# A change to a kernel

A Trainium2 kernel in raw Bass. Each change is traced through the code before it is run; then its result is given, and at the end why.

## The inputs

The reference program's inputs, by name, type and shape:

~~~text
x: float32 [8, 256, 160]
ctx_2048: float32 [8, 512, 256]
fside_S_0: float32 [256]
L0_xattn_Wq: float32 [160, 160]
L0_xattn_Wk: float32 [256, 160]
L0_xattn_Wv: float32 [256, 160]
L0_xattn_Wk_ip: float32 [256, 160]
L0_xattn_Wv_ip: float32 [256, 160]
L0_xattn_Wout: float32 [160, 160]
L0_xattn_bout: float32 [160]
L1_xattn_Wq: float32 [160, 160]
L1_xattn_Wk: float32 [160, 256]
L1_xattn_Wv: float32 [160, 256]
L1_xattn_Wk_ip: float32 [160, 256]
L1_xattn_Wv_ip: float32 [160, 256]
L1_xattn_Wo: float32 [160, 160]
L1_xattn_bo: float32 [160]
~~~

## The kernel

This version passes the check below. Parts that the changes do not touch are left out, as marked.

~~~python
from contextlib import ExitStack
import concourse.bass as bass
from concourse import mybir
F32 = mybir.dt.float32
BF16 = mybir.dt.bfloat16
ACT = mybir.ActivationFunctionType
ALU = mybir.AluOpType
AX = mybir.AxisListType.X
B, S, C, CD, L, T = 8, 256, 160, 256, 512, 77
H = 20
D = C // H
SCALE = float(D) ** -0.5
SEM_SCALE = 0.5
P = 128
LAYERS = 2
ITEMS = LAYERS * B
HG = 4
NG = H // HG
QT = S // P
KC = L // P
PARTS = 3
STACK = PARTS * PARTS * D
MROW = 96
MR = 2 * PARTS
KROWS = MROW + MR
RING = 10
FUSED = 4
VW = 32
IPC = 9
class Signal:
    def __init__(self, sem, per, unit=1):
        self.sem, self.per, self.unit = sem, per, unit
    def start(self, eng):
        eng.sem_inc(self.sem, self.per * self.unit)
    def at(self, turn, count):
        return turn * (self.per * self.unit) + (self.per + count) * self.unit
def build(nc, xT, ctxT, mask, wk_text, wk_ip, wv_text, wv_ip, wq, wo, bo,
          ident, key_kind, value_ones, den_pick, first_rows, out):
    k_stack = nc.dram_tensor("k_stack", (LAYERS, B, PARTS, PARTS, D * H, L), BF16, kind="Internal").ap()
    q_stack = nc.dram_tensor("q_stack", (LAYERS, B, PARTS, PARTS, D * H, S), BF16, kind="Internal").ap()
    sem_q_dram = nc.dram_tensor("sem_q_dram", (B, P, QT, L - T), F32, kind="Internal").ap()
    sem_k_dram = nc.dram_tensor("sem_k_dram", (B, P, PARTS, KC * S), BF16, kind="Internal").ap()
    sem_k32_dram = nc.dram_tensor("sem_k32_dram", (B, P, KC * S), F32, kind="Internal").ap()
    x1_dram = nc.dram_tensor("x1_dram", (B, C, S), F32, kind="Internal").ap()
    CT = C - P
    with ExitStack() as ctx:
        def sb(name, shape, dt=F32):
            return ctx.enter_context(nc.sbuf_tensor(name, shape, dt))
        def sem(name):
            return ctx.enter_context(nc.semaphore(name))
# ... lines 51 to 61 left out
        mask_sb = sb("mask_sb", [P, LAYERS, QT])
        ctx_sb = sb("ctx_sb", [P, 2, L])
        x_sb = sb("x_sb", [P, 2, S])
        kt32 = sb("kt32", [P, 2, T])
        qt32 = sb("qt32", [P, 2, S])
        gram = sb("gram", [T, L])
        e_txt = sb("e_txt", [P, QT, T])
        p_txt = sb("p_txt", [P, QT, T])
        pT_txt = sb("pT_txt", [T, S])
        stat = sb("stat", [P, 4, QT])
        ks = sb("ks", [P, NG, HG, L], BF16)
        qs = sb("qs", [P, NG, HG, S], BF16)
        vals = sb("vals", [P, LAYERS, B, KC + 1, C])
        vtile = sb("vtile", [P, NG, KC, HG, VW])
# ... lines 76 to 82 stand in the diff
        mrow = sb("mrow", [MR * HG, S], BF16)
        pv_sb = sb("pv_sb", [P, S])
        inv = sb("inv", [P, QT, HG, 2])
        inv_wide = sb("inv_wide", [P, QT, HG, VW])
        sem_k32 = sb("sem_k32", [P, KC * S])
        hs = sb("hs", [P, NG, S])
        res = sb("res", [P, 2, S])
        y_sb = sb("y_sb", [P, 2, S])
        q_parts = sb("q_parts", [P, PARTS, 2 * S], BF16)
        q_rest = sb("q_rest", [P, 2 * S])
        UNITS = ["k0", "krem", "q", "k1", "s0", "s1"]
        flat = probs[:, :, :].rearrange("p a b -> p (a b)")
        half = PARTS * L // 2
# ... lines 96 to 101 stand in the diff
        misc = ctx.enter_context(nc.psum_tensor("misc", [P, 512], F32))
        pbank = [sc[0][:, 0, :], sc[0][:, 1, :], sc[1][:, 0, :], sc[1][:, 1, :],
# ... lines 104 to 111 stand in the diff
        waited_dve = sem("waited_dve")
        ctx_in = Signal(sem("ctx_in"), 2, 16)
        x_in = Signal(sem("x_in"), 2, 16)
        products = Signal(sem("products"), 16)
        act_prep = Signal(sem("act_prep"), 20)
        dve_prep = Signal(sem("dve_prep"), 13)
        split_done = Signal(sem("split_done"), 12)
        unit_stored = [Signal(sem(f"stored_{u}"), k, 16) for u, k in zip(UNITS, (3, 6, 6, 3, 1, 1))]
        sem_q_stored = Signal(sem("sem_q_stored"), 1, 16)
        sem_k32_stored = Signal(sem("sem_k32_stored"), 1, 16)
        prep_signals = [ctx_in, x_in, products, act_prep, dve_prep, split_done, sem_q_stored, sem_k32_stored, *unit_stored]
        kq_in = [Signal(sem(f"kq_in{g}"), 2, 16) for g in range(NG)]
        a_ready = Signal(sem("a_ready"), 2 * H)
        a_taken = Signal(sem("a_taken"), 2 * H)
        m_split = Signal(sem("m_split"), 4 * NG)
        m_turned = Signal(sem("m_turned"), NG)
        m_row_out = Signal(sem("m_row_out"), NG)
        m_row_in = Signal(sem("m_row_in"), HG * NG, 16)
        s_ready = Signal(sem("s_ready"), H)
        probs_ready = Signal(sem("probs_ready"), H)
# ... lines 132 to 144 left out
        y_ready = Signal(sem("y_ready"), 2)
# ... lines 146 to 148 left out
        q1_rest = Signal(sem("q1_rest"), 1)
# ... lines 150 to 155 left out
        dma_signals = [ctx_in, x_in, *unit_stored, sem_q_stored, sem_k32_stored, *kq_in, m_row_in, sem_q_in, sem_k_in,
                       res_in, y_stored, q1_stored]
        N_WEIGHTS = 6 + 5 * LAYERS
        pe_job = {n: i + 1 for i, n in enumerate(
            ["k0", "krem", "q", "k1", "gram", "v0", "v1", "v2",
             "txt", "v3", "v4", "pT", "semq0", "semq1", "s0", "s1"])}
        act_job = {n: i + 1 for i, n in enumerate(
            ["k0_32", "k0_hi", "krem_32", "krem_hi", "q_32", "q_hi", "k1_hi", "gram", "v0", "v1", "v2",
             "e0", "e1", "v3", "v4", "pT", "s0_32", "s0_hi", "s1_32", "s1_hi"])}
        dve_job = {n: i + 1 for i, n in enumerate(
            ["k0_r", "krem_r", "q_r", "k1_r", "max", "nmax", "rsum", "p0", "p1", "semq0", "semq1",
             "s0_r", "s1_r"])}
        block = ctx.enter_context(nc.Block())
        def passes(item):
            def run(eng):
                for layer in range(LAYERS):
# ... lines 172 to 175 left out
                    item(n0 + B - 1, layer)
            return run
        def q1_here(n, layer):
            return (layer == 0 and not (isinstance(n, int) and n == 0)) or (isinstance(n, int) and n == B)
        def made(layer, j):
            return (2, 1, 4, 3)[j] if layer == 0 else j + 1
        def y_here(n):
            return not (isinstance(n, int) and n == 0)
        @block.sync
        def _(sp):
# ... lines 186 to 209 left out
            const(mask_sb[:, 0, :], mask)
            def store_batch(b, load_next):
                for u, name in enumerate(UNITS):
                    if name == "s0":
                        if load_next:
# ... lines 215 to 221 stand in the diff
                    if name in ("s0", "s1"):
# ... lines 223 to 229 stand in the diff
                            dst = k_stack[int(name[1]), b, r, :, 0:P, :]
                            sp.dma_start(dst.rearrange("i c k -> c i k"), src).then_inc(done, 16)
                        elif name == "krem":
                            for layer in range(LAYERS):
                                dst = k_stack[layer, b, r, :, P:C, :]
                                sp.dma_start(dst.rearrange("i c k -> c i k"),
                                             src[layer * CT:(layer + 1) * CT]).then_inc(done, 16)
                        else:
                            dst = q_stack[0, b, :, r, 0:P, :]
# ... lines 239 to 255 stand in the diff
                sp.dma_start(qs[0:STACK, g, :, :], q_stack[layer, b].rearrange(
                    "j i (d h) k -> (j i d) h k", d=D)[:, HG * g:HG * g + HG, :]).then_inc(kq_in[g].sem, 16)
            def load_sem_q(n, b):
                sp.dma_start(sem_q[:, :, :], sem_q_dram[b]).then_inc(sem_q_in.sem, 16)
            def m_rows(n, g):
# ... lines 261 to 270 stand in the diff
                edge = isinstance(n, int)
                last_of_layer = edge and b == B - 1
                nxt = None if edge and n == ITEMS - 1 else ((1, 0) if last_of_layer else (layer, b + 1))
                for g in range(NG):
                    if g == 0 and layer == 0:
# ... lines 276 to 278 left out
                        sp.dma_start(sem_k32[:, :], sem_k32_dram[b]).then_inc(sem_k_in.sem, 16)
                    if g >= 1 and nxt is not None:
                        sp.wait_ge(s_ready.sem, s_ready.at(n, HG * g))
                        if g == 1 and nxt[0] == 1:
                            sp.wait_ge(q1_stored.sem, q1_stored.at(nxt[1], 6))
                        load_kq(*nxt, g - 1)
# ... lines 285 to 293 stand in the diff
                        src = xT if layer == 0 else x1_dram
                        sp.dma_start(res[:, 0, :], src[b, 0:P, :]).then_inc(res_in.sem, 16)
                        sp.dma_start(res[0:CT, 1, :], src[b, P:C, :]).then_inc(res_in.sem, 16)
# ... lines 297 to 313 stand in the diff
                sp.dma_start(dst[0:P, :], y_sb[:, 0, :]).then_inc(y_stored.sem, 16)
                sp.dma_start(dst[P:C, :], y_sb[0:CT, 1, :]).then_inc(y_stored.sem, 16)
            passes(item)(sp)
            store_y(ITEMS - 1, 1)
            sp.wait_ge(y_stored.sem, y_stored.at(ITEMS - 1, 2))
        @block.gpsimd
# ... lines 320 to 330 stand in the diff
                    pool.wait_ge(unit_stored[u].sem, unit_stored[u].at(b, 0))
                    pool.sem_inc(waited_pool, 1)
# ... lines 333 to 336 left out
            def place_values(n, layer, b, g):
# ... lines 338 to 342 left out
                pool.tensor_copy(vtile[:, g, 0:1, :, 0:D], v(0, 1))
                pool.tensor_copy(vtile[:, g, :, :, IPC:IPC + D], v(1, KC + 1)).then_inc(v_placed.sem, 1)
# ... lines 345 to 362 left out
            def widen(n, layer, g):
# ... lines 364 to 366 left out
                shape = (P, QT, HG, IPC)
                pool.tensor_copy(inv_wide[:, :, :, 0:IPC], inv[:, :, :, 0:1].broadcast_to(shape))
                pool.tensor_tensor(inv_wide[:, :, :, IPC:2 * IPC], inv[:, :, :, 1:2].broadcast_to(shape),
                                   mask_sb[:, layer, :].rearrange("p (t a b) -> p t a b", a=1, b=1)
                                   .broadcast_to(shape), ALU.mult).then_inc(inv_widened.sem, 1)
# ... lines 372 to 378 stand in the diff
            def item(n, layer):
                b = n - layer * B
                edge = isinstance(n, int)
                last_of_layer = edge and b == B - 1
                nxt = None if edge and n == ITEMS - 1 else ((1, 0) if last_of_layer else (layer, b + 1))
                for g in range(NG):
                    if g < NG - 1:
                        split_max(n, g + 1)
                    elif nxt is not None:
                        split_max(n + 1, 0)
                    if g == 0:
                        if not (edge and n == 0):
                            pool.wait_ge(pv_ready.sem, pv_ready.at(n, 0))
                        place_values(n, layer, b, NG - 1)
                    if g >= 2 and nxt is not None:
                        pool.wait_ge(pv_ready.sem, pv_ready.at(n, g - 1))
                        place_values(n + 1, *nxt, g - 2)
                    if g == NG - 1 and nxt is not None:
                        pool.wait_ge(pv_ready.sem, pv_ready.at(n, NG - 1))
                        place_values(n + 1, *nxt, NG - 2)
                    if g > 0:
# ... lines 400 to 406 stand in the diff
                        pool.tensor_copy(q_parts[:, 1, :], q_rest[:, :]).then_inc(q1_split.sem, 1)
                        pool.wait_ge(q1_split.sem, q1_split.at(n - 1, 1))
# ... lines 409 to 411 left out
            widen(ITEMS - 1, 1, NG - 1)
        @block.tensor
        def _(pe):
# ... lines 415 to 417 left out
            def free_bank(b, name):
                last = {"k0": ("a", "e1", 0), "krem": ("a", "v3", 0), "q": ("a", "v4", 0), "k1": ("a", "pT", 0),
                        "gram": ("d", "semq0", 0), "v0": ("d", "semq1", 0), "v1": ("d", "s0_r", 0),
                        "v2": ("d", "s1_r", 0), "txt": ("d", "k0_r", 1), "v3": ("d", "krem_r", 1),
                        "v4": ("d", "q_r", 1), "pT": ("d", "k1_r", 1), "semq0": ("a", "gram", 1),
                        "semq1": ("a", "v0", 1), "s0": ("a", "v1", 1), "s1": ("a", "v2", 1)}[name]
                sig, jobs = (act_prep, act_job) if last[0] == "a" else (dve_prep, dve_job)
                pe.wait_ge(sig.sem, sig.at(b, jobs[last[1]] - (0 if last[2] else sig.per)))
            def done(mm):
                mm.then_inc(products.sem, 1)
            pe.wait_ge(gram_zeroed, 1)
            with pe.Fori(0, B) as b:
                def keys(name, cols):
                    o = pbank[(pe_job[name] - 1) % 8]
                    free_bank(b, name)
                    for w, ks_ in ((wkt, slice(0, T)), (wki, slice(T, L))):
# ... lines 434 to 460 left out
                free_bank(b, "gram")
                for a in range(2):
                    mm = pe.matmul(pbank[4][0:T, T:L], ctx_sb[:, a, 0:T], ctx_sb[:, a, T:L],
# ... lines 464 to 468 left out
                pe.wait_ge(act_prep.sem, act_prep.at(b, act_job["q_32"]))
                for t in range(QT):
                    pe.matmul(pbank[0][:, t * T:(t + 1) * T], qt32[:, 0, t * P:(t + 1) * P], kt32[:, 0, :],
                              start=True, stop=False)
                    mm = pe.matmul(pbank[0][:, t * T:(t + 1) * T], qt32[0:CT, 1, t * P:(t + 1) * P],
# ... lines 474 to 477 left out
                free_bank(b, "pT")
                pe.wait_ge(dve_prep.sem, dve_prep.at(b, dve_job["p1"]))
                for t in range(QT):
                    mm = pe.transpose(pbank[3][0:T, t * P:(t + 1) * P], p_txt[:, t, :], id_f[:, :])
                done(mm)
                pe.wait_ge(act_prep.sem, act_prep.at(b, act_job["pT"]))
                for t in range(QT):
                    free_bank(b, f"semq{t}")
                    done(pe.matmul(pbank[4 + t][:, 0:L - T], pT_txt[:, t * P:(t + 1) * P], gram[:, T:L],
                                   start=True, stop=True))
                for h in range(2):
                    free_bank(b, f"s{h}")
                    for c in range(2):
                        k = 2 * h + c
# ... lines 492 to 499 stand in the diff
                    pe.wait_ge(kq_in[g].sem, kq_in[g].at(n, 2))
                j, t = divmod(i, QT)
                pe.wait_ge(a_taken.sem, a_taken.at(n, 2 * HG * g + i - 1))
                pe.matmul(bank[t][:, :], qs[0:MROW, g, j, t * P:(t + 1) * P], ks[0:MROW, g, j, :],
                          start=True, stop=True).then_inc(a_ready.sem, 1)
            def by_key(n, layer, g, j):
                h = HG * g + j
                o = sc[j % 2]
                here = layer == 0 and j % 2 == 0
                if made(layer, j) == 1:
                    pe.wait_ge(m_row_in.sem, m_row_in.at(n, HG * (g + 1)))
                if g == 0 and here and j == 0:
                    pe.wait_ge(sem_k_in.sem, sem_k_in.at(n, 2))
                if layer == 0 and j % 2:
                    pe.wait_ge(s_added.sem, s_added.at(n, 2 * g + j // 2))
                else:
                    pe.wait_ge(probs_ready.sem, probs_ready.at(n, h - 1))
                for half_ in range(2):
                    for c in range(2):
                        k = 2 * half_ + c
                        mm = pe.matmul(o[:, half_, c * S:(c + 1) * S], ks[0:KROWS, g, j, k * P:(k + 1) * P],
                                       qs[0:KROWS, g, j, :], start=(not here or c == 0), stop=not here,
                                       skip_group_check=here)
                    if here:
                        for i in range(PARTS):
                            mm = pe.matmul(o[:, half_, :], id_b[:, :], sem_k[:, i, half_ * L:(half_ + 1) * L],
                                           start=False, stop=(i == PARTS - 1), skip_group_check=True)
                mm.then_inc(s_ready.sem, 1)
            def times_values(n, g, chunks):
# ... lines 529 to 532 left out
                for c in chunks:
                    for j in range(HG):
                        mm = pe.matmul(pv_bank[VW * j:VW * (j + 1), 0:S], vtile[:, g, c, j, :],
                                       probs[:, (HG * g + j) % RING, c * S:(c + 1) * S],
                                       start=(c == 0), stop=(c == KC - 1))
                if KC - 1 in chunks:
                    mm.then_inc(pv_ready.sem, 1)
            def denominators(n, g):
                pe.wait_ge(pv_copied.sem, pv_copied.at(n, g + 1))
                for t in range(QT):
                    mm = pe.matmul(pv_bank[:, S + t * 2 * HG:S + (t + 1) * 2 * HG], pv_sb[:, t * P:(t + 1) * P],
                                   pick_sb[:, :], start=True, stop=True)
                mm.then_inc(den_ready.sem, 1)
            def turn_inverses(n, g):
                pe.wait_ge(inv_widened.sem, inv_widened.at(n, g + 1))
                for t in range(QT):
                    mm = pe.transpose(pv_bank[:, S + t * P:S + (t + 1) * P],
                                      inv_wide[:, t, :, :].rearrange("p h r -> p (h r)"), id_f[:, :])
                mm.then_inc(scale_ready.sem, 1)
            def turn_max(n, g):
                pe.wait_ge(m_split.sem, m_split.at(n, 4 * (g + 1)))
                pe.wait_ge(m_row_out.sem, m_row_out.at(n, g))
                for t in range(QT):
                    mm = pe.transpose(misc[0:MR * HG, :].bitcast(BF16)[:, t * P:(t + 1) * P],
                                      mpart[:, t, :, :, :].rearrange("p a b c -> p (a b c)"), id_b[:, :])
                mm.then_inc(m_turned.sem, 1)
# ... lines 559 to 565 stand in the diff
                    mm = pe.matmul(misc[0:c1 - c0, m * S:(m + 1) * S], wo_sb[:, layer, g, c0:c1],
                                   hs[:, g, :], start=(g == 0), stop=(g == NG - 1))
                if 2 * NG - 1 in steps:
# ... lines 569 to 575 stand in the diff
                    mm = pe.matmul(o, wq_sb[0:CT, 1, 1, m * P:(m + 1) * P], y_sb[0:CT, 1, :],
                                   start=False, stop=True)
                mm.then_inc(q1_mm.sem, 1)
# ... lines 579 to 584 stand in the diff
                final = edge and n == ITEMS - 1
                heads = (1, 0, 3, 2) if layer == 0 else (0, 1, 2, 3)
                for g in range(NG):
                    ahead = (n, g + 2) if g + 2 < NG else (None if final else (n + 1, g + 2 - NG))
                    before = (n, g - 1) if g > 0 else (None if edge and n == 0 else (n - 1, NG - 1))
                    def a(i):
                        if ahead is not None:
                            by_query(*ahead, i)
# ... lines 593 to 641 stand in the diff
            denominators(n, NG - 1)
            turn_inverses(n, NG - 1)
            pe.wait_ge(hs_ready.sem, hs_ready.at(n, NG))
            for m, (c0, c1) in enumerate(((0, P), (P, C))):
                for g in range(NG):
                    mm = pe.matmul(misc[0:c1 - c0, m * S:(m + 1) * S], wo_sb[:, 1, g, c0:c1],
# ... lines 648 to 650 left out
        def _(act):
# ... lines 652 to 655 left out
            with act.Fori(0, B) as b:
                def bank_of(name):
                    return pbank[(pe_job[name] - 1) % 8]
                def copy(name, dst, src, **kw):
                    return act.activation(dst, src, kw.pop("func", ACT.Copy), **kw).then_inc(act_prep.sem, 1)
                def high_part(u):
                    act.wait_ge(unit_stored[u].sem, unit_stored[u].at(b, 0))
                    copy("hi", parts[u][:, 0, :], bank_of(UNITS[u]))
                def values(i):
                    act.wait_ge(products.sem, products.at(b, pe_job[f"v{i}"]))
                    keep = {"scale": rows_sb[:, i:i + 1]} if i < 2 else {}
                    copy("v", vals[:, :, bass.ds(b, 1), i, :].rearrange("p l a c -> p (l a) c"),
                         bank_of(f"v{i}")[:, 0:LAYERS * C].rearrange("p (l c) -> p l c", l=LAYERS), **keep)
                act.wait_ge(products.sem, products.at(b, pe_job["k0"]))
                copy("k32", kt32[:, 0, :], bank_of("k0")[:, 0:T])
                high_part(0)
                act.wait_ge(products.sem, products.at(b, pe_job["krem"]))
                copy("k32", kt32[0:CT, 1, :], bank_of("krem")[0:CT, 0:T])
                high_part(1)
                act.wait_ge(products.sem, products.at(b, pe_job["q"]))
                copy("q32", qt32[:, :, :].rearrange("p a s -> p (a s)"), bank_of("q"))
# ... lines 677 to 679 left out
                act.wait_ge(products.sem, products.at(b, pe_job["gram"]))
                copy("gram", gram[:, T:L], bank_of("gram")[0:T, T:L], scale=SEM_SCALE)
                for i in range(3):
                    values(i)
                act.wait_ge(dve_prep.sem, dve_prep.at(b, dve_job["nmax"]))
                for t in range(QT):
                    copy("e", e_txt[:, t, :], bank_of("txt")[:, t * T:(t + 1) * T], func=ACT.Exp,
# ... lines 687 to 689 left out
                act.wait_ge(products.sem, products.at(b, pe_job["pT"]))
                copy("pT", pT_txt[:, :], bank_of("pT")[0:T, 0:S])
# ... lines 692 to 700 stand in the diff
                h = HG * g + j
                if layer == 0 and j % 2:
# ... lines 703 to 709 left out
            def take_m_rows(n, g):
                act.wait_ge(m_turned.sem, m_turned.at(n, g + 1))
                act.wait_ge(m_row_in.sem, m_row_in.at(n, HG * g))
                act.activation(mrow[:, :], misc[0:MR * HG, :].bitcast(BF16)[:, 0:S], ACT.Copy)\
                    .then_inc(m_row_out.sem, 1)
            def copy_pv(n, g):
                act.wait_ge(pv_ready.sem, pv_ready.at(n, g + 1))
                act.wait_ge(hs_ready.sem, hs_ready.at(n, g))
                act.activation(pv_sb[:, :], pv_bank[:, 0:S], ACT.Copy).then_inc(pv_copied.sem, 1)
            take_m_rows(0, 0)
            def item(n, layer):
# ... lines 721 to 738 stand in the diff
            passes(item)(act)
            copy_pv(ITEMS - 1, NG - 1)
        @block.vector
# ... lines 742 to 747 stand in the diff
                    return pbank[(pe_job[name] - 1) % 8]
                def take_rest(u):
                    name = UNITS[u]
                    dve.wait_ge(act_prep.sem, act_prep.at(b, act_job[name + "_hi"]))
                    dve.wait_ge(split_done.sem, split_done.at(b, 2 * u + 2 - split_done.per))
                    dve.tensor_tensor(rest[u], bank_of(name), parts[u][:, 0, :], ALU.subtract)\
                        .then_inc(dve_prep.sem, 1)
# ... lines 755 to 757 left out
                dve.tensor_reduce(stat[:, 0, :], bank_of("txt")[:, 0:QT * T].rearrange("p (t k) -> p t k", t=QT),
                                  AX, ALU.max).then_inc(dve_prep.sem, 1)
                dve.wait_ge(dve_prep.sem, dve_prep.at(b, dve_job["max"]))
                dve.tensor_scalar(stat[:, 1, :], stat[:, 0, :], -SCALE, None, ALU.mult).then_inc(dve_prep.sem, 1)
                dve.wait_ge(act_prep.sem, act_prep.at(b, act_job["e1"]))
                dve.reciprocal(stat[:, 3, :], stat[:, 2, :]).then_inc(dve_prep.sem, 1)
                dve.wait_ge(dve_prep.sem, dve_prep.at(b, dve_job["rsum"]))
                for t in range(QT):
                    dve.tensor_scalar(p_txt[:, t, :], e_txt[:, t, :], stat[:, 3, t:t + 1], None, ALU.mult)\
                        .then_inc(dve_prep.sem, 1)
# ... lines 768 to 774 stand in the diff
                j, t = divmod(i, QT)
                if layer == 0 and g == 0 and i == 0:
# ... lines 777 to 779 left out
                dve.tensor_reduce(mx[:, g, t, 0, j:j + 1], bank[t][:, 0:T], AX, ALU.max)
# ... lines 781 to 787 stand in the diff
                    dve.tensor_reduce(mx[:, g, t, 1, j:j + 1], bank[t][:, T:L], AX, ALU.max)\
                        .then_inc(a_taken.sem, 1)
            def invert(n, g):
                dve.wait_ge(den_ready.sem, den_ready.at(n, g + 1))
                dve.wait_ge(inv_widened.sem, inv_widened.at(n, g))
                dve.reciprocal(inv[:, :, :, :].rearrange("p t h k -> p (t h k)"),
                               pv_bank[:, S:S + QT * 2 * HG]).then_inc(inv_ready.sem, 1)
            def normalise(n, g):
                dve.wait_ge(scale_ready.sem, scale_ready.at(n, g + 1))
                dve.tensor_tensor(hs[:, g, :], pv_sb[:, :], pv_bank[:, S:2 * S], ALU.mult)\
# ... lines 798 to 803 stand in the diff
                dve.wait_ge(pv_ready.sem, pv_ready.at(n, (h - RING) // HG + 1))
                dve.tensor_tensor(probs[:, h % RING, :], sc[1][:, :, :].rearrange("p a b -> p (a b)"),
                                  sem_k32[:, :], ALU.add).then_inc(s_added.sem, 1)
            def finish(n, layer):
                dve.wait_ge(y_mm.sem, y_mm.at(n, 1))
                dve.wait_ge(res_in.sem, res_in.at(n, 2))
                dve.wait_ge(y_stored.sem, y_stored.at(n, 0))
                for m, rows in enumerate((P, CT)):
# ... lines 812 to 817 stand in the diff
            def item(n, layer):
                edge = isinstance(n, int)
                final = edge and n == ITEMS - 1
                next_layer = 1 if edge and n == B - 1 else layer
                for g in range(NG):
                    ahead = (n, layer, g + 2) if g + 2 < NG else (None if final else (n + 1, next_layer, g + 2 - NG))
                    before = (n, g - 1) if g > 0 else (None if edge and n == 0 else (n - 1, NG - 1))
                    def a(*which):
                        for i in which:
                            if ahead is not None:
                                maxima(*ahead, i)
                    a(0)
                    if layer == 0:
                        add_semantic(n, g, 1)
# ... lines 832 to 846 stand in the diff
                            .then_inc(q1_rest.sem, 1)
            passes(item)(dve)
            invert(ITEMS - 1, NG - 1)
            normalise(ITEMS - 1, NG - 1)
            finish(ITEMS - 1, 1)
def kernel(x, ctx_2048, fside_S_0, L0_xattn_Wq, L0_xattn_Wk, L0_xattn_Wv, L0_xattn_Wk_ip, L0_xattn_Wv_ip,
           L0_xattn_Wout, L0_xattn_bout, L1_xattn_Wq, L1_xattn_Wk, L1_xattn_Wv, L1_xattn_Wk_ip,
           L1_xattn_Wv_ip, L1_xattn_Wo, L1_xattn_bo):
    import numpy as np
    import concourse.bacc as bacc
    from concourse.bass_utils import run_bass_kernel_spmd
    f = np.float32
    def dims_first(w):
        return np.asarray(w).reshape(w.shape[0], H, D).transpose(0, 2, 1).reshape(w.shape[0], C)
    def side_by_side(w0, w1):
        w0, w1 = dims_first(w0), dims_first(w1)
        pad = np.zeros((CD, 3 * P - 2 * C), f)
        return np.concatenate([w0[:, :P], w1[:, :P], w0[:, P:], w1[:, P:], pad], axis=1)
    def by_value_rows(w):
        rows = np.zeros((NG, HG, VW, C), f)
        w = np.asarray(w).reshape(NG, HG, D, C)
# ... lines 868 to 870 left out
    wq = np.zeros((LAYERS, C, 2 * P), f)
    wq[0, :, :C] = dims_first(L0_xattn_Wq)
    wq[1, :, :C] = dims_first(np.asarray(L1_xattn_Wq).T)
    kind = np.zeros((MR, L), f)
    kind[:PARTS, :T] = -1
    kind[PARTS:, T:] = -1
    ones = np.zeros((P, KC, VW), f)
    ones[:T, 0, D] = 1
    ones[T:, 0, IPC + D] = 1
    ones[:, 1:, IPC + D] = 1
    den_pick = np.zeros((P, HG, 2), f)
# ... lines 882 to 884 left out
    first_rows = np.zeros((P, 2), f)
    first_rows[:T, 0] = 1
    first_rows[T:, 1] = 1
    arrays = {
        "xT": np.asarray(x).transpose(0, 2, 1),
        "ctxT": np.asarray(ctx_2048).transpose(0, 2, 1),
        "mask": np.asarray(fside_S_0).reshape(QT, P).T,
        "wk_text": side_by_side(L0_xattn_Wk, np.asarray(L1_xattn_Wk).T),
        "wk_ip": side_by_side(L0_xattn_Wk_ip, np.asarray(L1_xattn_Wk_ip).T),
        "wv_text": np.concatenate([np.asarray(L0_xattn_Wv), np.asarray(L1_xattn_Wv).T], axis=1),
        "wv_ip": np.concatenate([np.asarray(L0_xattn_Wv_ip), np.asarray(L1_xattn_Wv_ip).T], axis=1),
        "wq": wq,
# ... lines 897 to 904 stand in the diff
    arrays = {k: np.ascontiguousarray(v) for k, v in arrays.items()}
    nc = bacc.Bacc("TRN2", target_bir_lowering=False, num_devices=1)
    args = [nc.dram_tensor(k, v.shape, mybir.dt.from_np(v.dtype), kind="ExternalInput").ap()
            for k, v in arrays.items()]
    out = nc.dram_tensor("out", (B, C, S), F32, kind="ExternalOutput").ap()
    build(nc, *args, out)
    r = run_bass_kernel_spmd(nc, [arrays], core_ids=[0])
    return np.ascontiguousarray(r.results[0]["out"].transpose(0, 2, 1))
~~~

## The check

Each version is built for the chip and then run in the instruction-level simulator with its race detector on. The run must end, and the outputs must be finite and agree with the reference within bounds. A version can fail by a data race, a semaphore race, a deadlock, NaN or inf, wrong values, a read of memory that it has not written, or a refusal by the build. The simulator fills memory that was never written with NaN and refuses most reads of bytes that still belong to an earlier tile.

## Change 1, to the kernel above

~~~diff
--- before.py
+++ after.py
@@ -76,7 +76,7 @@
         probs = sb("probs", [P, RING, KC * S])
         sem_q = sb("sem_q", [P, QT, L - T])
         sem_k = sb("sem_k", [P, PARTS, KC * S], BF16)
-        fused = sb("fused", [P, FUSED, L - T], BF16)
+        fused = sb("fused", [P, FUSED * (L - T)], BF16)
         mx = sb("mx", [P, NG, QT, 2, HG])
         mres = sb("mres", [P, QT, 2, HG])
         mpart = sb("mpart", [P, QT, 2, PARTS, HG], BF16)
@@ -96,6 +96,8 @@
         parts = [flat[:, u * half:(u + 1) * half].bitcast(BF16).rearrange("p (a b) -> p a b", a=PARTS)
                  for u in range(6)]
         rest = [flat[:, 6 * half + u * L:6 * half + (u + 1) * L] for u in range(6)]
+        sem_k32_out = flat[:, 6 * (half + L):6 * (half + L) + KC * S]
+        sem_q_out = fused[:, :].bitcast(F32).rearrange("p (t k) -> p t k", t=QT)
         bank = [ctx.enter_context(nc.psum_tensor(f"bank{i}", [P, 512], F32)) for i in range(2)]
         sc = [ctx.enter_context(nc.psum_tensor(f"by_key{i}", [P, 2, 512], F32)) for i in range(2)]
         pv_bank = ctx.enter_context(nc.psum_tensor("pv_bank", [P, 512], F32))
@@ -104,8 +106,9 @@
                  bank[0][:, :], bank[1][:, :], pv_bank[:, :], misc[:, :]]
         keys_in = sem("keys_in")
         weights_in = sem("weights_in")
-        init_done = sem("init_done")
+        zeroed = sem("zeroed")
         gram_zeroed = sem("gram_zeroed")
+        pool_init = sem("pool_init")
         kinds_in = sem("kinds_in")
         id_b_ready = sem("id_b_ready")
         waited_pool = sem("waited_pool")
@@ -215,7 +218,7 @@
                             sp.wait_ge(products.sem, products.at(b, pe_job["v4"]))
                             load_batch(b + 1)
                         sp.wait_ge(dve_prep.sem, dve_prep.at(b, dve_job["semq1"]))
-                        sp.dma_start(sem_q_dram[b], sem_q[:, :, :]).then_inc(sem_q_stored.sem, 16)
+                        sp.dma_start(sem_q_dram[b], sem_q_out).then_inc(sem_q_stored.sem, 16)
                     sp.wait_ge(split_done.sem, split_done.at(b, 2 * u + 2))
                     done = unit_stored[u].sem
                     src = parts[u]
@@ -223,7 +226,7 @@
                         h = int(name[1])
                         sp.dma_start(sem_k_dram[b, :, :, h * L:(h + 1) * L], src).then_inc(done, 16)
                         if name == "s1":
-                            sp.dma_start(sem_k32_dram[b], sem_k32[:, :]).then_inc(sem_k32_stored.sem, 16)
+                            sp.dma_start(sem_k32_dram[b], sem_k32_out).then_inc(sem_k32_stored.sem, 16)
                         continue
                     for r in range(PARTS):
                         if name in ("k0", "k1"):
@@ -239,17 +242,6 @@
                             sp.dma_start(dst.rearrange("j c k -> c j k"), src[:, :, 0:S]).then_inc(done, 16)
                             dst = q_stack[0, b, :, r, P:C, :]
                             sp.dma_start(dst.rearrange("j c k -> c j k"), src[0:CT, :, S:2 * S]).then_inc(done, 16)
-            with sp.Fori(0, B - 1) as b:
-                store_batch(b, True)
-            store_batch(B - 1, False)
-            sp.wait_ge(init_done, 4)
-            for g in range(NG):
-                for j in range(HG):
-                    sp.dma_start(ks[MROW:KROWS, g, j, :], key_kind).then_inc(kinds_in, 16)
-                    sp.dma_start(vtile[:, g, :, j, :], value_ones).then_inc(kinds_in, 16)
-            for s in (*unit_stored, sem_q_stored, sem_k32_stored):
-                sp.wait_ge(s.sem, s.at(B - 1, s.per))
-            sp.wait_ge(kinds_in, 2 * H * 16)
             def load_kq(layer, b, g):
                 sp.dma_start(ks[0:STACK, g, :, :], k_stack[layer, b].rearrange(
                     "j i (d h) k -> (j i d) h k", d=D)[:, HG * g:HG * g + HG, :]).then_inc(kq_in[g].sem, 16)
@@ -261,10 +253,22 @@
                 sp.wait_ge(m_row_out.sem, m_row_out.at(n, g + 1))
                 for j in range(HG):
                     sp.dma_start(qs[MROW:KROWS, g, j, :], mrow[j:MR * HG:HG, :]).then_inc(m_row_in.sem, 16)
+            sp.wait_ge(zeroed, 2)
+            sp.dma_start(ks[MROW:KROWS, :, :, :].rearrange("r g j k -> r (g j k)"), key_kind).then_inc(kinds_in, 16)
             for g in range(NG):
-                if g == 0:
-                    load_sem_q(0, 0)
+                sp.dma_start(vtile[:, g, :, :, :], value_ones).then_inc(kinds_in, 16)
+            store_batch(0, True)
+            for s in (*unit_stored, sem_q_stored, sem_k32_stored):
+                sp.wait_ge(s.sem, s.at(0, s.per))
+            for g in range(NG - 1):
                 load_kq(0, 0, g)
+            load_sem_q(0, 0)
+            with sp.Fori(1, B - 1) as b:
+                store_batch(b, True)
+            store_batch(B - 1, False)
+            for s in (*unit_stored, sem_q_stored, sem_k32_stored):
+                sp.wait_ge(s.sem, s.at(B - 1, s.per))
+            load_kq(0, 0, NG - 1)
             m_rows(0, 0)
             def item(n, layer):
                 b = n - layer * B
@@ -285,9 +289,13 @@
                     elif g == 0 and not (edge and n == 0):
                         sp.wait_ge(s_ready.sem, s_ready.at(n, 0))
                         load_kq(layer, b, NG - 1)
-                    if g == 1 and y_here(n):
+                    if g == 2 and y_here(n):
                         store_y(n - 1, 0 if edge and n == B else layer)
-                    if g == 2:
+                    if g < NG - 1:
+                        m_rows(n, g + 1)
+                    elif nxt is not None:
+                        m_rows(n + 1, 0)
+                    if g == 3:
                         sp.wait_ge(y_ready.sem, y_ready.at(n, 0))
                         if layer == 1:
                             sp.wait_ge(y_stored.sem, y_stored.at(b, 2))
@@ -297,17 +305,13 @@
                     if g == 3 and layer == 0 and not last_of_layer:
                         sp.wait_ge(a_taken.sem, a_taken.at(n, 2 * H))
                         load_sem_q(n + 1, b + 1)
-                    if g == 3 and q1_here(n, layer):
+                    if g == 4 and q1_here(n, layer):
                         sp.wait_ge(q1_split.sem, q1_split.at(n - 1, 2))
                         for r in range(PARTS):
                             sp.dma_start(q_stack[1, n - 1, :, r, 0:P, :].rearrange("j c k -> c j k"),
                                          q_parts[:, :, 0:S]).then_inc(q1_stored.sem, 16)
                             sp.dma_start(q_stack[1, n - 1, :, r, P:C, :].rearrange("j c k -> c j k"),
                                          q_parts[0:CT, :, S:2 * S]).then_inc(q1_stored.sem, 16)
-                    if g < NG - 1:
-                        m_rows(n, g + 1)
-                    elif nxt is not None:
-                        m_rows(n + 1, 0)
             def store_y(n, layer):
                 sp.wait_ge(y_ready.sem, y_ready.at(n, 2))
                 dst = (x1_dram if layer == 0 else out)[n - layer * B]
@@ -320,11 +324,8 @@
         def _(pool):
             for s in pool_signals:
                 s.start(pool)
-            pool.memset(mask_sb[:, 1, :], 1.0).then_inc(init_done, 1)
-            pool.memset(gram[:, 0:T], 0.0).then_inc(gram_zeroed, 1)
-            pool.memset(ks[:, :, :, :], 0.0).then_inc(init_done, 1)
-            pool.memset(qs[:, :, :, :], 0.0).then_inc(init_done, 1)
-            pool.memset(inv_wide[:, :, :, :], 0.0).then_inc(init_done, 1)
+            pool.memset(mask_sb[:, 1, :], 1.0).then_inc(pool_init, 1)
+            pool.memset(inv_wide[:, :, :, :], 0.0).then_inc(pool_init, 1)
             with pool.Fori(0, B) as b:
                 for u, name in enumerate(UNITS):
                     pool.wait_ge(dve_prep.sem, dve_prep.at(b, dve_job[name + "_r"]))
@@ -372,7 +373,7 @@
             pool.wait_ge(weights_in, N_WEIGHTS * 16)
             for s in (act_prep,):
                 pool.wait_ge(s.sem, s.at(B - 1, act_job["s1_hi"]))
-            pool.wait_ge(kinds_in, 2 * H * 16)
+            pool.wait_ge(kinds_in, (1 + NG) * 16)
             for g in range(NG - 1):
                 place_values(0, 0, 0, g)
             split_max(0, 0)
@@ -400,7 +401,7 @@
                         widen(n, layer, g - 1)
                     elif not (edge and n == 0):
                         widen(n - 1, 0 if edge and n == B else layer, NG - 1)
-                    if g == 1 and q1_here(n, layer):
+                    if g == 3 and q1_here(n, layer):
                         pool.wait_ge(q1_rest.sem, q1_rest.at(n - 1, 1))
                         pool.wait_ge(q1_stored.sem, q1_stored.at(n - 1, 0))
                         pool.sem_inc(waited_pool, 1)
@@ -492,8 +493,8 @@
                         mm = pe.matmul(pbank[6 + h][:, c * S:(c + 1) * S], gram[:, k * P:(k + 1) * P],
                                        pT_txt[:, :], start=True, stop=True)
                     done(mm)
-            pe.wait_ge(dve_prep.sem, dve_prep.at(B - 1, dve_prep.per))
-            pe.wait_ge(act_prep.sem, act_prep.at(B - 1, act_prep.per))
+            pe.wait_ge(dve_prep.sem, dve_prep.at(B - 1, dve_job["semq1"]))
+            pe.wait_ge(act_prep.sem, act_prep.at(B - 1, act_job["pT"]))
             pe.wait_ge(id_b_ready, 1)
             def by_query(n, g, i):
                 if i == 0:
@@ -559,7 +560,7 @@
             def project_out(n, layer, steps):
                 if 0 in steps:
                     pe.wait_ge(hs_ready.sem, hs_ready.at(n, NG))
-                    pe.wait_ge(m_row_out.sem, m_row_out.at(n + 1, 2))
+                    pe.wait_ge(m_row_out.sem, m_row_out.at(n + 1, 3))
                 for step in steps:
                     m, g = divmod(step, NG)
                     c0, c1 = ((0, P), (P, C))[m]
@@ -569,7 +570,7 @@
                     mm.then_inc(y_mm.sem, 1)
             def project_q1(n):
                 pe.wait_ge(y_ready.sem, y_ready.at(n, 2))
-                pe.wait_ge(m_row_out.sem, m_row_out.at(n + 1, 3))
+                pe.wait_ge(m_row_out.sem, m_row_out.at(n + 1, 4))
                 for m in range(2):
                     o = misc[:, m * S:(m + 1) * S]
                     pe.matmul(o, wq_sb[:, 1, 0, m * P:(m + 1) * P], y_sb[:, 0, :], start=True, stop=False)
@@ -579,6 +580,7 @@
             for g in range(2):
                 for i in range(QT * HG):
                     by_query(0, g, i)
+            pe.wait_ge(dve_prep.sem, dve_prep.at(B - 1, dve_prep.per))
             turn_max(0, 0)
             def item(n, layer):
                 edge = isinstance(n, int)
@@ -593,49 +595,52 @@
                     def values(*chunks):
                         if before:
                             times_values(*before, chunks)
-                    if g == 0:
-                        a(0)
+                    def turn():
+                        if g == 2 and y_here(n):
+                            pe.wait_ge(y_ready.sem, y_ready.at(n - 1, 2))
+                        if g == 3 and q1_here(n, layer):
+                            pe.wait_ge(q1_rest.sem, q1_rest.at(n - 1, 1))
+                        if g < NG - 1:
+                            turn_max(n, g + 1)
+                        elif not final:
+                            turn_max(n + 1, 0)
+                    def out_steps(*steps):
+                        if g == 1 and y_here(n):
+                            project_out(n - 1, 0 if edge and n == B else layer, steps)
+                    by_key(n, layer, g, heads[0])
+                    a(0)
+                    if g == 0 and layer == 0:
+                        turn()
                         values(0, 1)
                         a(1)
                         values(2, 3)
-                        by_key(n, layer, g, heads[0])
+                        by_key(n, layer, g, heads[1])
                         a(2)
-                        by_key(n, layer, g, heads[1])
                     else:
-                        by_key(n, layer, g, heads[0])
-                        a(0)
                         by_key(n, layer, g, heads[1])
                         a(1)
+                        turn()
                         values(0, 1)
                         a(2)
+                        out_steps(0, 1)
                         values(2, 3)
                     a(3)
-                    if g < NG - 1:
-                        if g == 1 and y_here(n):
-                            pe.wait_ge(y_ready.sem, y_ready.at(n - 1, 2))
-                        if g == 2 and q1_here(n, layer):
-                            pe.wait_ge(q1_rest.sem, q1_rest.at(n - 1, 1))
-                        turn_max(n, g + 1)
-                    elif not final:
-                        turn_max(n + 1, 0)
+                    out_steps(2, 3)
                     by_key(n, layer, g, heads[2])
                     a(4)
+                    out_steps(4, 5)
                     if before:
                         denominators(*before)
+                    if g == 2 and q1_here(n, layer):
+                        project_q1(n - 1)
                     by_key(n, layer, g, heads[3])
                     a(5)
+                    out_steps(6, 7)
+                    a(6)
+                    out_steps(8, 9)
+                    a(7)
                     if before:
                         turn_inverses(*before)
-                    a(6)
-                    if g == 0 and y_here(n):
-                        out_layer = 0 if edge and n == B else layer
-                        project_out(n - 1, out_layer, range(0, NG))
-                        a(7)
-                        project_out(n - 1, out_layer, range(NG, 2 * NG))
-                    else:
-                        a(7)
-                    if g == 1 and q1_here(n, layer):
-                        project_q1(n - 1)
             passes(item)(pe)
             n = ITEMS - 1
             times_values(n, NG - 1, range(KC))
@@ -692,9 +697,9 @@
                 for h in range(2):
                     act.wait_ge(products.sem, products.at(b, pe_job[f"s{h}"]))
                     act.wait_ge(sem_k32_stored.sem, sem_k32_stored.at(b, 0))
-                    copy("s32", sem_k32[:, h * L:(h + 1) * L], bank_of(f"s{h}"))
+                    copy("s32", sem_k32_out[:, h * L:(h + 1) * L], bank_of(f"s{h}"))
                     high_part(4 + h)
-            for s in unit_stored:
+            for s in (*unit_stored, sem_k32_stored):
                 act.wait_ge(s.sem, s.at(B - 1, s.per))
             act.wait_ge(split_done.sem, split_done.at(B - 1, split_done.per))
             def exponentials(n, layer, g, j):
@@ -721,18 +726,18 @@
                 edge = isinstance(n, int)
                 for g in range(NG):
                     exponentials(n, layer, g, 0)
+                    if g < NG - 1:
+                        take_m_rows(n, g + 1)
+                    elif not (edge and n == ITEMS - 1):
+                        take_m_rows(n + 1, 0)
                     exponentials(n, layer, g, 1)
                     if g > 0:
                         copy_pv(n, g - 1)
                     elif not (edge and n == 0):
                         copy_pv(n - 1, NG - 1)
-                    if g < NG - 1:
-                        take_m_rows(n, g + 1)
-                    elif not (edge and n == ITEMS - 1):
-                        take_m_rows(n + 1, 0)
                     exponentials(n, layer, g, 2)
                     exponentials(n, layer, g, 3)
-                    if g == 1 and q1_here(n, layer):
+                    if g == 2 and q1_here(n, layer):
                         act.wait_ge(q1_mm.sem, q1_mm.at(n - 1, 1))
                         act.wait_ge(q1_stored.sem, q1_stored.at(n - 1, 0))
                         act.activation(q_parts[:, 0, :], misc[:, :], ACT.Copy).then_inc(q1_hi.sem, 1)
@@ -742,6 +747,9 @@
         def _(dve):
             for s in dve_signals:
                 s.start(dve)
+            dve.memset(gram[:, 0:T], 0.0).then_inc(gram_zeroed, 1)
+            for t in (ks, qs):
+                dve.memset(t[:, :, :, :].rearrange("p g j k -> p (g j k)").bitcast(F32), 0.0).then_inc(zeroed, 1)
             dve.wait_ge(weights_in, N_WEIGHTS * 16)
             with dve.Fori(0, B) as b:
                 def bank_of(name):
@@ -768,7 +776,7 @@
                 dve.wait_ge(sem_q_stored.sem, sem_q_stored.at(b, 0))
                 for t in range(QT):
                     dve.wait_ge(products.sem, products.at(b, pe_job[f"semq{t}"]))
-                    dve.tensor_copy(sem_q[:, t, :], bank_of(f"semq{t}")[:, 0:L - T]).then_inc(dve_prep.sem, 1)
+                    dve.tensor_copy(sem_q_out[:, t, :], bank_of(f"semq{t}")[:, 0:L - T]).then_inc(dve_prep.sem, 1)
                 for u in range(4, 6):
                     take_rest(u)
             def maxima(n, layer, g, i):
@@ -781,7 +789,7 @@
                 if layer == 0:
                     dve.wait_ge(a_taken.sem, a_taken.at(n, i + 1 - FUSED))
                     dve.sem_inc(waited_dve, 1)
-                    dve.tensor_tensor_reduce(fused[:, i % FUSED, :], bank[t][:, T:L], sem_q[:, t, :], 1.0,
+                    dve.tensor_tensor_reduce(fused[:, i % FUSED * (L - T):(i % FUSED + 1) * (L - T)], bank[t][:, T:L], sem_q[:, t, :], 1.0,
                                              -3.0e38, ALU.add, ALU.max, mx[:, g, t, 1, j:j + 1])\
                         .then_inc(a_taken.sem, 1)
                 else:
@@ -798,6 +806,9 @@
                     .then_inc(hs_ready.sem, 1)
             def add_semantic(n, g, j):
                 h = HG * g + j
+                if g == 0 and j == 1 and isinstance(n, int) and n == 0:
+                    for s in (*unit_stored, sem_k32_stored):
+                        dve.wait_ge(s.sem, s.at(B - 1, s.per))
                 if g == 0 and j == 1:
                     dve.wait_ge(sem_k_in.sem, sem_k_in.at(n, 2))
                 dve.wait_ge(s_ready.sem, s_ready.at(n, HG * g + made(0, j)))
@@ -812,6 +823,7 @@
                     dve.scalar_tensor_tensor(out=y_sb[0:rows, m, :], in0=misc[0:rows, m * S:(m + 1) * S],
                                              scalar=bo_sb[0:rows, layer, m:m + 1], in1=res[0:rows, m, :],
                                              op0=ALU.add, op1=ALU.add).then_inc(y_ready.sem, 1)
+            dve.wait_ge(sem_q_stored.sem, sem_q_stored.at(B - 1, 1))
             for g in range(2):
                 for i in range(QT * HG):
                     maxima(0, 0, g, i)
@@ -832,15 +844,15 @@
                     a(1, 2, 3, 4)
                     if layer == 0:
                         add_semantic(n, g, 3)
+                    a(5)
                     if before:
                         invert(*before)
-                    a(5, 6)
+                    a(6, 7)
+                    if g == 1 and y_here(n):
+                        finish(n - 1, 0 if edge and n == B else layer)
                     if before:
                         normalise(*before)
-                    a(7)
-                    if g == 0 and y_here(n):
-                        finish(n - 1, 0 if edge and n == B else layer)
-                    if g == 1 and q1_here(n, layer):
+                    if g == 2 and q1_here(n, layer):
                         dve.wait_ge(q1_hi.sem, q1_hi.at(n - 1, 1))
                         dve.wait_ge(q1_split.sem, q1_split.at(n - 1, 0))
                         dve.tensor_tensor(q_rest[:, :], misc[:, :], q_parts[:, 0, :], ALU.subtract)\
@@ -897,8 +909,8 @@
         "wo": np.stack([by_value_rows(L0_xattn_Wout), by_value_rows(np.asarray(L1_xattn_Wo).T)]),
         "bo": np.stack([np.asarray(L0_xattn_bout), np.asarray(L1_xattn_bo)]),
         "ident": np.eye(P, dtype=f),
-        "key_kind": kind.astype(mybir.dt.np(BF16)),
-        "value_ones": ones,
+        "key_kind": np.tile(kind.astype(mybir.dt.np(BF16)), (1, H)),
+        "value_ones": np.repeat(ones[:, :, None], HG, axis=2),
         "den_pick": den_pick.reshape(P, 2 * HG),
         "first_rows": first_rows,
     }
~~~

### Trace

1. Diff in order.
- `fused` is flattened to `[P, FUSED*(L-T)]`.
- `sem_k32_out` aliases `flat`/`probs`; `sem_q_out` aliases `fused`.
- `init_done` gives way to `zeroed` and `pool_init`.
- Prep stores read the aliases.
- SP's prologue is reordered: key-kind and ones DMAs first, batch 0 peeled, early `load_kq(0,0,0..3)` and `load_sem_q`.
- SP item: `store_y` at g=2, `m_rows` earlier, res at g=3, q1 store at g=4.
- Pool: two memsets stay, `kinds_in` count becomes `(1+NG)*16`, q1 split at g=3.
- PE: weaker gate after prep, later `dve_prep` wait, new group order with `turn`, `out_steps`, `project_q1` at g=2.
- ACT: s32 copies to the alias, `take_m_rows` earlier, q1 at g=2.
- DVE: memsets of `gram`, `ks`, `qs`; two new store waits; `finish` before `normalise` at g=1; q1 rest at g=2.
- Host arrays are tiled.

2. Shapes. `half` = 768, so `sem_k32_out` covers 6*(768+512) = 7680 to 8704 of `flat`'s 10*1024 = 10240. `fused` has 4*435 = 1740 bf16 = 870 fp32 = 2*435, which fits the `t=2` view. `key_kind` becomes [6, 512*20] against `ks` row 5*4*512 = 10240. `value_ones` becomes [P,4,4,32], matching `vtile[:, g]`. The memset view is 5120 fp32 words for `ks`. These agree.

3. Does anything overwrite the aliases before the stores read them? DVE's semq copy waits `sem_q_stored.at(b, 0)`; the first `fused` use follows `sem_q_stored.at(B-1, 1)`. For `probs`, ACT now waits `(*unit_stored, sem_k32_stored)` and `split_done`. After the prep, DVE writes `probs` only in `add_semantic`; its first call, n=0 g=0 j=1, waits the same stores. Closed.

4. The removed SP block held `init_done` 4 and `kinds_in`. The key-kind DMA and `load_kq` follow `sp.wait_ge(zeroed, 2)`, both increments from DVE's `ks` and `qs` memsets. Six DMAs give 96, and Pool waits (1+5)*16 = 96. Does PE read rows 96..101 of `ks` without it? `by_query` reads `0:MROW` only. `by_key` follows `turn_max(0,0)`, which waits `m_split`, incremented by Pool after its `kinds_in` wait. Ordered.

5. Nothing printed waits on `pool_init`. Are `mask_sb[:,1,:]` and `inv_wide` safe? Both are written and next touched by Pool. Before any widen, Pool waits `act_prep` at `s1_hi` of the last batch; ACT there has waited earlier stores, which SP issued after `split_done`, incremented by Pool work behind the memsets. The Trainium skill states that the GpSimd queue is strict FIFO and each core finishes its share before the next instruction, so a later completed Pool instruction covers the memsets. The chain closes it.

6. PE gate. `pe_job` maps semq0, semq1 to `pbank[4]`, `[5]`, that is `bank[0]`, `bank[1]`. `by_query(0,...)` writes those only, and `dve_job["semq1"]` covers their last readers. `pT` on ACT covers banks 0 to 3 last read (txt, v3, v4, pT). `misc` is bank 7, read last by `s1_r`; the full `dve_prep` wait precedes `turn_max(0,0)`.

7. Early loads: SP waits all stores at batch 0 before `load_kq(0,0,g)`; later batches write other DRAM slices. `sem_q` is no longer a prep buffer. The fifth `load_kq` comes before the items, and counts of two per `kq_in[g]` hold.

8. `misc` in a middle item n. PE g=1: `turn_max(n,2)`, then `project_out(n-1)` waits `m_row_out.at(n,3)`, i.e. `take_m_rows(n,0..2)`; ACT does the third at g=1 after its first exponential, whose scores PE already issued. Steps 0..9 run m=0 fully before m=1, and step 9 raises `y_mm`. DVE `finish` follows a(6,7). The next turn, g=2, waits `y_ready.at(n-1,2)`. `project_q1` at g=2 waits `m_row_out.at(n,4)`; the turn at g=3 waits `q1_rest`. No overlap on the bank.

9. `hs` is now read by `project_out(n-1)` at g=1, the same group in which `normalise(n,0)` writes `hs[:,0,:]`. DVE runs `finish(n-1)`, waiting `y_mm.at(n-1,1)`, before that normalise. For n=0 there is no project. Ordered.

10. Suspected cycle at g=3, layer 0: DVE's `maxima(n+1,0,0)` needs `sem_q`, loaded by SP only after `m_rows(n,4)`, which needs `m_row_out.at(n,5)`. ACT's take needs PE's turn at g=3. PE reaches it through `by_key(1)`, a(0), `by_key(0)`, a(1); a(1) waits `a_taken.at(n+1,0)`, all of item n, finished at g=2. `m_split.at(n,20)` needs maxima of (n,4), also g=2. `q1_rest` comes at DVE g=2. None needs the blocked maxima, so SP advances.

11. Other SP orders. `store_y(n-1)` at g=2 waits DVE's g=1 finish. Res at g=3 waits `y_ready.at(n,0)`. The q1 store at g=4 waits Pool's g=3 split. `q1_stored.at(0,6)` is needed at n=7 and filled in item 1; batch 7 is filled at n=8, needed at n=14. No cycle.

12. `normalise` now follows a(7), so a(1) of the next group no longer implies it is done before `times_values` writes `pv_bank`. The waits of `times_values` are left out. In the earlier passing order, g=0 issued values straight after a(0), which needed only a(6) of the previous group and thus did not imply normalise either; an explicit wait there is therefore implied. Score readiness: DVE's `add_semantic(n,g,3)` needs three `s_ready`, and PE's third `by_key` needs only the add for j=1. Invert after a(5) has denominators issued before PE's last `by_key`; `turn_inverses` after a(7) precedes normalise's need. Last item: `ahead` is None for g≥3, and the epilogue finishes group 4.

13. Weighing: each removed wait has a replacement or a transitive chain. The riskiest new access is DVE writing `probs` over `sem_k32_out`, closed by the n=0 wait in `add_semantic`; the next is the SP reorder at g=3, which runs free. The left-out waits on `pv_bank` are the remaining doubt. The forecast is a pass.

Verdict before the run: it passes the check (chance of passing: 82 in 100).

### Result

The version passed the check.

## Why change 1 passed

A near version deadlocked:

~~~text
DeadlockException: Deadlock detected!
simulate(): machine quiescent with 6 timeline(s) still parked — deadlock:
  The program has branches, so an instruction said to be still to come may never run.
  Core 0: PL is stuck at I-1035 (EventSemaphore, just before kernel.py:344): kinds_in (Sem105) is 96 and must be >= 640. Everything found on this core that adds to it has run; SP I-101 (DMACopy, kernel.py:259) is the last in program order.
[cut]
~~~

From that version to this one:

~~~diff
--- before.py
+++ after.py
@@ -374,5 +374,5 @@
             for s in (act_prep,):
                 pool.wait_ge(s.sem, s.at(B - 1, act_job["s1_hi"]))
-            pool.wait_ge(kinds_in, 2 * H * 16)
+            pool.wait_ge(kinds_in, (1 + NG) * 16)
             for g in range(NG - 1):
                 place_values(0, 0, 0, g)
~~~

The easiest place to break is the changed count on `kinds_in`. The old prologue issued two DMAs per head, 2*20 = 40, each adding 16: 640. The change replaces them with one `key_kind` DMA over all of `ks[MROW:KROWS, :, :, :]` and one `value_ones` DMA per group, so 1 + 5 = 6 DMAs and 96. Pool's wait moves with it: `pool.wait_ge(kinds_in, (1 + NG) * 16)`. Since 96 is the whole total, Pool goes on only when all six have landed; the Trainium skill says only the full increment means that the data is there.

The near version differs in that one line and kept `2 * H * 16`. Its message reads `kinds_in (Sem105) is 96 and must be >= 640`, and says that everything found that adds to it has run. Pool thus never reached `place_values`, and five other timelines parked too.

The rule comes from the code and the message: a wait can ask for no more than its producers add. The other risk, DVE writing `probs` over `sem_k32_out` while SP stores it, is closed by the store waits added to `add_semantic` at n = 0, with ACT waiting on the same stores.

The trace in hindsight. The forecast was right. Step 4 decided it: six DMAs give 96 and Pool waits (1+5)*16 = 96, the very number in the near version's message. Step 12 rested on left-out lines: the wait in `times_values` that keeps `pv_bank` from being overwritten before `normalise` was inferred from the old order at g = 0, where values followed a(0). The pass settles that doubt for the checker, as it does the SP reorder of step 10 and the unwaited `pool_init` of step 5. None of the three is settled for a chip: not run.

To carry over. When many small DMAs are merged into fewer larger ones, recount the semaphore total at 16 per DMA and check every wait on that semaphore, on all engines, against the new total.
